# Adjacency-weighted masked attention over layer-normalised nodes with a residual sum

A Trainium2 kernel in raw Bass, and a series of changes to it. Each change is traced through the code, then its result is given.

The kernel first folds the weight matrices into `a_sb` and `vproj`, then streams 32 key and value tiles into SBUF in `value_phase`, projecting the values and taking maxima that set fp16 scales. `q_phase` normalises eight groups of four row tiles, applies Relu, projects them to queries, and splits queries, keys and values into high and low fp16 halves; the queries go through `q_scratch` in DRAM. `main_phase` handles 32 row blocks of eight 512-column chunks: TensorE forms scores in PSUM, ScalarE scales them and takes the exponential, VectorE multiplies by the adjacency and masks, and TensorE transposes the probabilities and multiplies them by the values, 10 and 11 chunks behind. `finish` divides by the softmax sum, and adds the residual row to which GpSimd has added the output bias. Every engine runs its own stream, peeled calls around a `Fori`, and hand-written semaphore counts order reads, writes and buffer reuse between engines.

## The inputs

The reference program's inputs, by name, type and shape:

~~~text
x: float32 [4096, 512]
adj: float32 [4096, 4096]
L0_gnn_key: float32 [4096, 512]
L0_gnn_value: float32 [4096, 512]
L0_gnn_Wq: float32 [512, 512]
L0_gnn_bq: float32 [512]
L0_gnn_Wk: float32 [512, 512]
L0_gnn_bk: float32 [512]
L0_gnn_Wv: float32 [512, 512]
L0_gnn_bv: float32 [512]
L0_gnn_Wm: float32 [512, 512]
L0_gnn_bm: float32 [512]
~~~

## The kernel

This version passes the check below.

~~~python
import concourse.bass as bass
from concourse import mybir
from contextlib import ExitStack
def adjacency_attention(
    nc: bass.Bass,
    x: bass.AP,
    adj: bass.AP,
    key: bass.AP,
    value: bass.AP,
    Wq: bass.AP,
    bq: bass.AP,
    Wk: bass.AP,
    bk: bass.AP,
    Wv: bass.AP,
    bv: bass.AP,
    Wm: bass.AP,
    bm: bass.AP,
    out: bass.AP,
):
    fp32 = mybir.dt.float32
    fp16 = mybir.dt.float16
    i32 = mybir.dt.int32
    ALU = mybir.AluOpType
    ACT = mybir.ActivationFunctionType
    AX = mybir.AxisListType
    N, D = x.shape
    P = 128
    NT = N // P
    DT = D // P
    NC = N // 512
    CT = 512 // P
    NS = NT // CT
    EPS = 1e-5
    LIMIT = 1e-5
    MASKED = -1e9
    INV_ROOT = 1.0 / float(N) ** 0.5
    TOP = 2.0 ** 14
    PSCALE = 2.0 ** 14
    HLAG = 10
    VLAG = 11
    q_scratch = nc.dram_tensor("q_scratch", [NT, P, DT, 2, P], fp16, kind="Internal").ap()
    ctx = ExitStack()
    with ctx:
        def sb(name, shape, dt=fp32):
            return ctx.enter_context(nc.sbuf_tensor(name, shape, dt))
        def sem(name):
            return ctx.enter_context(nc.semaphore(name))
        key_sb = sb("key_sb", [P, NT, D])
        v_sb = sb("v_sb", [P, NT + 1, D])
        k16 = key_sb[:, :, :].bitcast(fp16).rearrange("p t (h f m) -> p t h f m", h=2, f=DT)
        v16 = v_sb[:, :, :].bitcast(fp16).rearrange("p t (h d) -> p t h d", h=2)
        arena = sb("arena", [P, 16 * 1024])
        ident = sb("ident", [P, P])
        ones = sb("ones", [P, P])
        out_bias = sb("out_bias", [P, D])
        wq_bk = sb("wq_bk", [P, D])
        scrap = sb("scrap", [P, D])
        bm_row = sb("bm_row", [1, D])
        b_cols = sb("b_cols", [P, 3, DT])
        q_bias = sb("q_bias", [P, DT])
        c_all = sb("c_all", [P, NT])
        c_cur = sb("c_cur", [P, 2])
        bq_bk = sb("bq_bk", [P, 1])
        kmax = sb("kmax", [P, NT])
        vmax = sb("vmax", [P, NT])
        kv_max = sb("kv_max", [P, 2])
        kv_row = sb("kv_row", [1, 2])
        top3 = sb("top3", [P, 3])
        pow3 = sb("pow3", [P, 3])
        rec3 = sb("rec3", [P, 3])
        scale3 = sb("scale3", [P, 3])
        inv3 = sb("inv3", [P, 3])
        q_sq = sb("q_sq", [P, 4])
        inv_qk = sb("inv_qk", [P, 1])
        inv_qk0 = sb("inv_qk0", [P, 1])
        inv_pv = sb("inv_pv", [P, 1])
        stats = sb("stats", [P, CT, 6])
        meanvar = sb("meanvar", [P, CT, 2])
        ln = sb("ln", [P, 6, CT])
        c_raw = sb("c_raw", [P, CT])
        chunk_max = sb("chunk_max", [P, NC])
        neg_max = sb("neg_max", [P, 2])
        den = sb("den", [P, 2])
        rden = sb("rden", [P, 2])
        def kib(at, size, shape=None, **dims):
            view = arena[:, at * 256:(at + size) * 256]
            return view.rearrange(shape, **dims) if shape else view
        wq_sb = kib(0, 8, "p (t n) -> p t n", t=DT)
        wk_sb = kib(8, 8, "p (t n) -> p t n", t=DT)
        wv_sb = kib(16, 8, "p (t n) -> p t n", t=DT)
        wm_sb = kib(24, 8, "p (t n) -> p t n", t=DT)
        wmT = kib(40, 8, "p (t n) -> p t n", t=DT)
        vproj = kib(32, 8, "p (t n) -> p t n", t=DT)
        a_sb = kib(16, 8, "p (t n) -> p t n", t=DT)
        b_rep = kib(48, 6, "p (b t n) -> p b t n", b=3, t=DT)
        a_sq = kib(56, 8, "p (t n) -> p t n", t=DT)
        val_in = kib(24, 8, "p (s n) -> p s n", s=4)
        valT = kib(40, 4, "p (s n) -> p s n", s=2)
        x_in = [kib(24, 8, "p (r n) -> p r n", r=CT), kib(56, 8, "p (r n) -> p r n", r=CT)]
        hT = [kib(0, 8, "p (f n) -> p f n", f=DT), kib(8, 8, "p (f n) -> p f n", f=DT)]
        qT_f32 = kib(44, 4, "p (s n) -> p s n", s=2)
        q_stage = kib(48, 8).bitcast(fp16).rearrange("p (r f h n) -> p r f h n", r=CT, f=DT, h=2)
        probs = [kib(0, 16), kib(16, 16)]
        adj_half = [kib(32, 8), kib(40, 8)]
        pT = kib(48, 4).bitcast(fp16).rearrange("p (s h n) -> p s h n", s=2, h=2)
        qT = kib(52, 4).bitcast(fp16).rearrange("p (s f h n) -> p s f h n", s=2, f=DT, h=2)
        x_row = kib(56, 4, "p (s n) -> p s n", s=2)
        o_row = kib(60, 4, "p (s n) -> p s n", s=2)
        bank = [ctx.enter_context(nc.psum_tensor(f"bank{i}", [P, 512], fp32)) for i in range(8)]
        s_wm, s_wv, s_wq, s_wk, s_b = (sem(n) for n in ("s_wm", "s_wv", "s_wq", "s_wk", "s_b"))
        s_bm = sem("s_bm")
        s_id0 = sem("s_id0")
        s_const = sem("s_const")
        s_rep = sem("s_rep")
        s_wmT_ps = sem("s_wmT_ps")
        s_wmT = sem("s_wmT")
        s_vproj_ps = sem("s_vproj_ps")
        s_vproj = sem("s_vproj")
        s_a_ps = sem("s_a_ps")
        s_a = sem("s_a")
        s_asq = sem("s_asq")
        s_rows_ps = sem("s_rows_ps")
        s_rows = sem("s_rows")
        s_norm_ps = sem("s_norm_ps")
        s_bound2 = sem("s_bound2")
        s_bound = sem("s_bound")
        s_val = [sem(f"s_val{i}") for i in range(4)]
        s_key = [sem(f"s_key{i}") for i in range(4)]
        s_vtr = sem("s_vtr")
        s_valT = sem("s_valT")
        s_vmm = sem("s_vmm")
        s_v = sem("s_v")
        s_kread = sem("s_kread")
        s_vmax = sem("s_vmax")
        s_kvmax = sem("s_kvmax")
        s_kvT = sem("s_kvT")
        s_kvrow = sem("s_kvrow")
        s_kvall = sem("s_kvall")
        s_scales = sem("s_scales")
        s_dve = sem("s_dve")
        s_x = [sem(f"s_x{i}") for i in range(2)]
        s_var = sem("s_var")
        s_sqrt = sem("s_sqrt")
        s_lnc = sem("s_lnc")
        s_ln = [sem(f"s_ln{i}") for i in range(7)]
        s_scrap = sem("s_scrap")
        s_h = sem("s_h")
        s_c = sem("s_c")
        s_hT_ps = sem("s_hT_ps")
        s_hT = sem("s_hT")
        s_q_ps = sem("s_q_ps")
        s_q32 = sem("s_q32")
        s_qhi = sem("s_qhi")
        s_qlo = sem("s_qlo")
        s_qout = sem("s_qout")
        s_kT_ps = sem("s_kT_ps")
        s_khi = sem("s_khi")
        s_klo = sem("s_klo")
        s_vhi = sem("s_vhi")
        s_vlo = sem("s_vlo")
        s_adj = [sem(f"s_adj{i}") for i in range(2)]
        s_qT = [sem(f"s_qT{i}") for i in range(2)]
        s_xrow = [sem(f"s_xrow{i}") for i in range(2)]
        s_xb = sem("s_xb")
        s_ccur = sem("s_ccur")
        s_qk = sem("s_qk")
        s_score = sem("s_score")
        s_times = sem("s_times")
        s_abs = sem("s_abs")
        s_mask = sem("s_mask")
        s_masked = sem("s_masked")
        s_nmax = sem("s_nmax")
        s_exp = sem("s_exp")
        s_tr = sem("s_tr")
        s_phi = sem("s_phi")
        s_plo = sem("s_plo")
        s_pv = sem("s_pv")
        s_rd = sem("s_rd")
        s_rden = sem("s_rden")
        s_fin = sem("s_fin")
        s_out = [sem(f"s_out{i}") for i in range(2)]
        x_t = x.rearrange("(t p) d -> t p d", p=P)
        x_s = x.rearrange("(s r p) d -> s p r d", p=P, r=CT)
        key_t = key.rearrange("(t p) d -> t p d", p=P)
        val_t = value.rearrange("(t p) d -> t p d", p=P)
        adj_t = adj.rearrange("(t p) (h m) -> t h p m", p=P, h=2)
        out_t = out.rearrange("(t p) d -> t p d", p=P)
        def row(view, b):
            if isinstance(b, int):
                return view[b]
            rest = " ".join("bcdef"[:len(view.shape) - 2])
            return view[bass.ds(b, 1)].rearrange(f"o a {rest} -> (o a) {rest}")
        def col(view, b, n=1):
            return view[:, b:b + n] if isinstance(b, int) else view[:, bass.ds(b, n)]
        def tile_of(tensor, t):
            if isinstance(t, int):
                return tensor[:, t, :]
            return tensor[:, bass.ds(t, 1), :].rearrange("p o n -> p (o n)")
        def half_of(tensor, t, h):
            view = tensor[:, :, :].bitcast(fp16)
            if isinstance(t, int):
                return view[:, t, h * D:(h + 1) * D]
            return view[:, bass.ds(t, 1), h * D:(h + 1) * D].rearrange("p o n -> p (o n)")
        def value_phase(eng, tile):
            for r in range(4):
                tile(r, r, False)
            with eng.Fori(4, NT - 7, 4) as t:
                for r in range(4):
                    tile(t + r, r, False)
            for r in range(4):
                tile(NT - 4 + r, r, r == 3)
        def q_phase(eng, prepare, project):
            prepare(0, 0)
            prepare(1, 1)
            project(0, 0)
            with eng.Fori(1, NS - 2, 2) as s:
                prepare(s + 1, 0)
                project(s, 1)
                prepare(s + 2, 1)
                project(s + 1, 0)
            project(NS - 1, 1)
        def main_phase(eng, block):
            for b in range(4):
                block(b, b % 2)
            with eng.Fori(4, NT - 1, 2) as b:
                block(b, 0)
                block(b + 1, 1)
            block(NT, 0)
            block(NT + 1, 1)
        def lagged(b, c, lag):
            back = (lag - c + NC - 1) // NC if lag > c else 0
            blk, chunk = b - back, c - lag + back * NC
            if isinstance(b, int) and not 0 <= blk < NT:
                return None
            return blk, chunk, back
        block_ = ctx.enter_context(nc.Block())
        @block_.sync
        def _(sp):
            sp.dma_start(wm_sb, Wm.rearrange("(t p) n -> p t n", p=P)).then_inc(s_wm, 16)
            sp.dma_start(wv_sb, Wv.rearrange("(t p) n -> p t n", p=P)).then_inc(s_wv, 16)
            for i, b in enumerate((bq, bk)):
                sp.dma_start(b_cols[:, i, :], b.rearrange("(p t) -> p t", p=P)).then_inc(s_b, 16)
            sp.dma_start(b_cols[:, 2, :], bv.rearrange("(t p) -> p t", p=P), allow_slow_non_contiguous=True).then_inc(s_b, 16)
            sp.dma_start(bm_row[:, :], bm.rearrange("(o n) -> o n", o=1)).then_inc(s_bm, 16)
            sp.dma_start(wq_sb, Wq.rearrange("(p t) n -> p t n", p=P)).then_inc(s_wq, 16)
            sp.dma_start(wk_sb, Wk.rearrange("(p t) n -> p t n", p=P)).then_inc(s_wk, 16)
            sp.wait_ge(s_wmT_ps, DT)
            def load_tile(t, r, last):
                if not (isinstance(t, int) and t < 4):
                    sp.wait_ge(s_vtr, t - 3)
                sp.dma_start(val_in[:, r, :], row(val_t, t)).then_inc(s_val[r], 16)
                if not (isinstance(t, int) and t < 4):
                    sp.wait_ge(s_kread, t - 3)
                sp.dma_start(tile_of(key_sb, t), row(key_t, t)).then_inc(s_key[r], 16)
            value_phase(sp, load_tile)
            sp.wait_ge(s_vtr, NT)
            def load_x(s, par):
                if isinstance(s, int) and s == 1:
                    sp.wait_ge(s_norm_ps, 1)
                if not (isinstance(s, int) and s < 2):
                    sp.wait_ge(s_hT_ps, DT * (s - 1))
                    sp.wait_ge(s_c, s - 1)
                sp.dma_start(x_in[par], row(x_s, s)).then_inc(s_x[par], 16)
            def store_q(s, par):
                sp.wait_ge(s_qlo, DT * (s + 1))
                dst = q_scratch.rearrange("(s r) p f h n -> s p r (f h n)", r=CT)
                sp.dma_start(row(dst, s), q_stage.rearrange("p r f h n -> p r (f h n)")).then_inc(s_qout, 16)
            q_phase(sp, load_x, store_q)
            sp.wait_ge(s_qout, 16 * NS)
            sp.wait_ge(s_hT_ps, DT * NS)
            sp.wait_ge(s_c, NS)
            sp.wait_ge(s_q_ps, DT * NS)
            sp.wait_ge(s_qlo, DT * NS)
            def block(b, par):
                if not (isinstance(b, int) and b >= NT):
                    load(b, par)
                if not (isinstance(b, int) and b < 2):
                    sp.wait_ge(s_fin, b - 1)
                    sp.dma_start(row(out_t, b - 2), o_row[:, par, :]).then_inc(s_out[par], 16)
            def load(b, par):
                if not (isinstance(b, int) and b < 2):
                    sp.wait_ge(s_qk, NC * (b - 1))
                sp.dma_start(qT[:, par].rearrange("p f h n -> p (f h n)"),
                             row(q_scratch, b).rearrange("p f h n -> p (f h n)")).then_inc(s_qT[par], 16)
                for h in range(2):
                    if not (isinstance(b, int) and b < 1):
                        sp.wait_ge(s_masked, NC * (b - 1) + 4 * h + 4)
                    sp.dma_start(adj_half[h], row(adj_t[:, h], b)).then_inc(s_adj[h], 16)
                if not (isinstance(b, int) and b < 2):
                    sp.wait_ge(s_fin, b - 1)
                sp.dma_start(x_row[:, par, :], row(x_t, b)).then_inc(s_xrow[par], 16)
            main_phase(sp, block)
            for par in range(2):
                sp.wait_ge(s_out[par], 16 * (NT // 2))
        @block_.gpsimd
        def _(gp):
            nc.gpsimd.memset(ident[:, :], 0.0).then_inc(s_id0, 1)
            nc.gpsimd.memset(ones[:, :], 1.0).then_inc(s_const, 1)
            gp.wait_ge(s_id0, 1)
            nc.gpsimd.affine_select(out=ident[:, :], in_=ident[:, :], compare_op=ALU.not_equal, fill=1.0,
                                    base=0, pattern=[[-1, P]], channel_multiplier=1).then_inc(s_const, 1)
            gp.wait_ge(s_rows, 3)
            def block(b, par):
                if isinstance(b, int) and b >= NT:
                    return
                gp.wait_ge(s_xrow[par], 16 * (b // 2 + 1) if isinstance(b, int) else 8 * (b - par) + 16)
                nc.gpsimd.tensor_tensor(x_row[:, par, :], x_row[:, par, :], out_bias[:, :],
                                        ALU.add).then_inc(s_xb, 1)
            main_phase(gp, block)
        @block_.tensor
        def _(pe):
            pe.wait_ge(s_const, 2)
            pe.wait_ge(s_wm, 16)
            for i in range(DT):
                for j in range(DT):
                    last = nc.tensor.transpose(bank[i][:, j * P:(j + 1) * P], wm_sb[:, j, i * P:(i + 1) * P],
                                               ident[:, :])
                last.then_inc(s_wmT_ps, 1)
            pe.wait_ge(s_wv, 16)
            pe.wait_ge(s_wmT, DT)
            for d in range(DT):
                for i in range(DT):
                    last = nc.tensor.matmul(bank[4 + d][:, :], wv_sb[:, i, d * P:(d + 1) * P], wmT[:, i, :],
                                            start=(i == 0), stop=(i == DT - 1))
                last.then_inc(s_vproj_ps, 1)
            pe.wait_ge(s_wq, 16)
            pe.wait_ge(s_wk, 16)
            for e in range(DT):
                for j in range(DT):
                    last = nc.tensor.matmul(bank[e][:, :], wq_sb[:, j, e * P:(e + 1) * P], wk_sb[:, j, :],
                                            start=(j == 0), stop=(j == DT - 1))
                last.then_inc(s_a_ps, 1)
            pe.wait_ge(s_rep, 3)
            pe.wait_ge(s_vproj, DT)
            for j in range(DT):
                nc.tensor.matmul(bank[4][:, :], b_rep[:, 1, j, :], wq_sb[:, j, :], start=(j == 0), stop=(j == DT - 1))
            pe.wait_ge(s_bm, 16)
            for i in range(DT):
                nc.tensor.matmul(bank[5][:, :], b_rep[:, 2, i, :], wmT[:, i, :], start=(i == 0), stop=False)
            nc.tensor.matmul(bank[5][:, :], ones[0:1, :], bm_row[:, :], start=False, stop=True)
            for f in range(DT):
                for j in range(DT):
                    nc.tensor.matmul(bank[6][:, f:f + 1], wk_sb[:, j, f * P:(f + 1) * P], b_cols[:, 0, j:j + 1],
                                     start=(j == 0), stop=(j == DT - 1))
            for j in range(DT):
                nc.tensor.matmul(bank[6][:, DT:DT + 1], b_rep[:, 0, j, :], b_cols[:, 1, j:j + 1],
                                 start=(j == 0), stop=(j == DT - 1))
            for j in range(DT):
                last = nc.tensor.matmul(bank[7][:, :], b_rep[:, 0, j, :], wk_sb[:, j, :],
                                        start=(j == 0), stop=(j == DT - 1))
            last.then_inc(s_rows_ps, 1)
            pe.wait_ge(s_rows, 1)
            pe.wait_ge(s_asq, DT)
            for e in range(DT):
                last = nc.tensor.matmul(bank[4][:, :], ones[:, :], a_sq[:, e, :], start=(e == 0), stop=(e == DT - 1))
            last.then_inc(s_norm_ps, 1)
            pe.wait_ge(s_a, DT)
            def transpose_value(t, r):
                pe.wait_ge(s_val[r], 16 * (t // 4 + 1) if isinstance(t, int) else 4 * (t - r) + 16)
                if not (isinstance(t, int) and t < 2):
                    pe.wait_ge(s_valT, t - 1)
                for d in range(DT):
                    last = nc.tensor.transpose(bank[r % 2][:, d * P:(d + 1) * P],
                                               val_in[:, r, d * P:(d + 1) * P], ident[:, :])
                last.then_inc(s_vtr, 1)
            transpose_value(0, 0)
            def value_tile(t, r, last_one):
                if not last_one:
                    transpose_value(t + 1, (r + 1) % 4) if r < 3 else transpose_next(t)
                pe.wait_ge(s_valT, t + 1)
                if not (isinstance(t, int) and t < 2):
                    pe.wait_ge(s_v, t - 1)
                for d in range(DT):
                    last = nc.tensor.matmul(bank[2 + r % 2][:, :], valT[:, r % 2, d * P:(d + 1) * P],
                                            vproj[:, d, :], start=(d == 0), stop=(d == DT - 1))
                last.then_inc(s_vmm, 1)
            def transpose_next(t):
                transpose_value(t + 1, 0)
            value_phase(pe, value_tile)
            pe.wait_ge(s_kvmax, 1)
            pe.wait_ge(s_rows, 4)
            for i in range(2):
                last = nc.tensor.matmul(bank[6][0:1, i * P:(i + 1) * P], kv_max[:, i:i + 1], ident[:, :],
                                        start=True, stop=True)
            last.then_inc(s_kvT, 1)
            pe.wait_ge(s_kvrow, 1)
            nc.tensor.matmul(bank[6][:, 0:2], ones[0:1, :], kv_row[:, :], start=True, stop=True).then_inc(s_kvall, 1)
            pe.wait_ge(s_valT, NT)
            pe.wait_ge(s_v, NT)
            def prepare(s, par):
                pe.wait_ge(s_h, s + 1)
                for e in range(DT):
                    if not (isinstance(s, int) and s == 0 and e < 2):
                        pe.wait_ge(s_hT, DT * s + e - 1)
                    for r in range(CT):
                        last = nc.tensor.transpose(bank[e % 2][:, r * P:(r + 1) * P],
                                                   x_in[par][:, r, e * P:(e + 1) * P], ident[:, :])
                    last.then_inc(s_hT_ps, 1)
            def project(s, par):
                pe.wait_ge(s_hT, DT * (s + 1))
                for f in range(DT):
                    first = isinstance(s, int) and s == 0 and f < 2
                    if not first:
                        pe.wait_ge(s_q32, DT * s + f - 1)
                    for e in range(DT):
                        last = nc.tensor.matmul(bank[2 + f % 2][:, :], a_sb[:, e, f * P:(f + 1) * P],
                                                hT[par][:, e, :], start=(e == 0), stop=(e == DT - 1))
                    last.then_inc(s_q_ps, 1)
                    if not first:
                        pe.wait_ge(s_klo, DT * s + f - 1)
                    if isinstance(s, int) and s == 0:
                        pe.wait_ge(s_key[f], 16 * NS)
                    for d in range(DT):
                        src = tile_of(key_sb, s * CT + f)[:, d * P:(d + 1) * P]
                        last = nc.tensor.transpose(bank[4 + f % 2][:, d * P:(d + 1) * P], src, ident[:, :])
                    last.then_inc(s_kT_ps, 1)
            prepare(0, 0)
            prepare(1, 1)
            for s in range(NS):
                project(s, s % 2)
                if s + 2 < NS:
                    prepare(s + 2, s % 2)
            pe.wait_ge(s_klo, NT)
            pe.wait_ge(s_vlo, NT)
            pe.wait_ge(s_q32, NT)
            pe.wait_ge(s_hT, NT)
            def block(b, par):
                for c in range(NC):
                    if not (isinstance(b, int) and b >= NT):
                        if c == 0:
                            pe.wait_ge(s_qT[par], 16 * (b // 2 + 1) if isinstance(b, int) else 8 * (b - par) + 16)
                        if not (isinstance(b, int) and b == 0 and c < 4):
                            pe.wait_ge(s_score, NC * b + c - 3)
                        for i, (f, hq, hk) in enumerate([(f, *hh) for f in range(DT) for hh in ((0, 0), (0, 1), (1, 0))]):
                            last = nc.tensor.matmul(bank[c % 4][:, :], qT[:, par, f, hq, :],
                                                    k16[:, c * CT:(c + 1) * CT, hk, f, :],
                                                    start=(i == 0), stop=(i == 3 * DT - 1))
                        last.then_inc(s_qk, 1)
                    at = lagged(b, c, HLAG)
                    if at:
                        tb, tc, back = at
                        src = probs[(par + back) % 2]
                        if tc == 0:
                            pe.wait_ge(s_exp, tb + 1)
                        if not (isinstance(tb, int) and tb == 0 and tc < 2):
                            pe.wait_ge(s_plo, NC * tb + tc - 1)
                        for k in range(CT):
                            m = tc * CT + k
                            last = nc.tensor.transpose(bank[4 + tc % 2][:, k * P:(k + 1) * P],
                                                       src[:, m * P:(m + 1) * P], ident[:, :])
                        last.then_inc(s_tr, 1)
                    at = lagged(b, c, VLAG)
                    if at:
                        vb, vc, back = at
                        pe.wait_ge(s_plo, NC * vb + vc + 1)
                        if vc == 0 and not (isinstance(vb, int) and vb < 2):
                            pe.wait_ge(s_fin, vb - 1)
                        o = bank[6 + (par + back) % 2]
                        for k in range(CT):
                            m = vc * CT + k
                            for i, (hp, hv) in enumerate(((0, 0), (0, 1), (1, 0))):
                                last = nc.tensor.matmul(o[:, :], pT[:, vc % 2, hp, k * P:(k + 1) * P], v16[:, m, hv, :],
                                                        start=(m == 0 and i == 0), stop=(m == NT - 1 and i == 2))
                        last.then_inc(s_pv, 1)
            main_phase(pe, block)
        @block_.scalar
        def _(act):
            def copy_banks(first, dst, ready, done):
                for i in range(DT):
                    act.wait_ge(ready, i + 1)
                    nc.scalar.activation(dst[:, i, :], bank[first + i][:, :], ACT.Copy).then_inc(done, 1)
            copy_banks(0, wmT, s_wmT_ps, s_wmT)
            copy_banks(4, vproj, s_vproj_ps, s_vproj)
            act.wait_ge(s_vproj_ps, DT)
            copy_banks(0, a_sb, s_a_ps, s_a)
            for i in range(DT):
                act.wait_ge(s_a, i + 1)
                nc.scalar.activation(a_sq[:, i, :], a_sb[:, i, :], ACT.Square).then_inc(s_asq, 1)
            def value_tile(t, r, last_one):
                if not (isinstance(t, int) and t < 2):
                    act.wait_ge(s_vmm, t - 1)
                act.wait_ge(s_vtr, t + 1)
                nc.scalar.activation(valT[:, r % 2, :], bank[r % 2][:, :], ACT.Copy).then_inc(s_valT, 1)
                if not (isinstance(t, int) and t == 0):
                    prev = t - 1
                    act.wait_ge(s_vmm, t)
                    nc.scalar.activation(tile_of(v_sb, t), bank[2 + (r + 1) % 2][:, :], ACT.Copy).then_inc(s_v, 1)
                if last_one:
                    act.wait_ge(s_vmm, t + 1)
                    nc.scalar.activation(tile_of(v_sb, t + 1), bank[2 + r % 2][:, :], ACT.Copy).then_inc(s_v, 1)
            value_phase(act, value_tile)
            act.wait_ge(s_bound2, 1)
            nc.scalar.activation(top3[:, 2:3], q_sq[:, 0:1], ACT.Sqrt).then_inc(s_bound, 1)
            def prepare(s, par):
                act.wait_ge(s_var, s + 1)
                nc.scalar.activation(ln[:, 1, :], ln[:, 0, :], ACT.Sqrt).then_inc(s_sqrt, 1)
                act.wait_ge(s_lnc, s + 1)
                for r in range(CT):
                    last = nc.scalar.activation(x_in[par][:, r, :], x_in[par][:, r, :], ACT.Relu,
                                                scale=ln[:, 2, r:r + 1], bias=ln[:, 5, r:r + 1])
                last.then_inc(s_h, 1)
                if not (isinstance(s, int) and s < 2):
                    act.wait_ge(s_q_ps, DT * (s - 1))
                for e in range(DT):
                    act.wait_ge(s_hT_ps, DT * s + e + 1)
                    nc.scalar.activation(hT[par][:, e, :], bank[e % 2][:, :], ACT.Copy).then_inc(s_hT, 1)
            def project(s, par):
                if isinstance(s, int) and s == 0:
                    act.wait_ge(s_scales, 1)
                for f in range(DT):
                    act.wait_ge(s_q_ps, DT * s + f + 1)
                    if not (isinstance(s, int) and s == 0 and f < 2):
                        act.wait_ge(s_qlo, DT * s + f - 1)
                    nc.scalar.activation(qT_f32[:, f % 2, :], bank[2 + f % 2][:, :], ACT.Identity,
                                         scale=scale3[:, 2:3], bias=q_bias[:, f:f + 1]).then_inc(s_q32, 1)
                    act.wait_ge(s_kT_ps, DT * s + f + 1)
                    nc.scalar.activation(half_of(key_sb, CT * s + f, 0), bank[4 + f % 2][:, :], ACT.Copy,
                                         scale=scale3[:, 0:1]).then_inc(s_khi, 1)
                    if not (isinstance(s, int) and s == 0 and f == 0):
                        act.wait_ge(s_vlo, DT * s + f)
                    nc.scalar.activation(half_of(v_sb, CT * s + f, 0), tile_of(v_sb, CT * s + f + 1), ACT.Copy,
                                         scale=scale3[:, 1:2]).then_inc(s_vhi, 1)
            q_phase(act, prepare, project)
            act.wait_ge(s_q_ps, NT)
            def block(b, par):
                for c in range(NC):
                    if not (isinstance(b, int) and b >= NT):
                        act.wait_ge(s_qk, NC * b + c + 1)
                        if c == 0:
                            act.wait_ge(s_ccur, b + 1)
                        if not (isinstance(b, int) and b < 2):
                            act.wait_ge(s_tr, NC * b + c - 2 * NC + 1)
                        nc.scalar.activation(probs[par][:, c * 512:(c + 1) * 512], bank[c % 4][:, :], ACT.Identity,
                                             scale=inv_qk[:, 0:1], bias=c_cur[:, par:par + 1]).then_inc(s_score, 1)
                    if c == 0 and not (isinstance(b, int) and not 0 < b <= NT):
                        act.wait_ge(s_nmax, b)
                        if not (isinstance(b, int) and b < 3):
                            act.wait_ge(s_rd, b - 2)
                        nc.scalar.activation(probs[1 - par], probs[1 - par], ACT.Exp,
                                             bias=neg_max[:, 1 - par:2 - par], scale=1.0,
                                             accum_out=den[:, 1 - par:2 - par]).then_inc(s_exp, 1)
                    at = lagged(b, c, HLAG)
                    if at:
                        tb, tc, back = at
                        act.wait_ge(s_tr, NC * tb + tc + 1)
                        if not (isinstance(tb, int) and tb == 0 and tc < 2):
                            act.wait_ge(s_pv, NC * tb + tc - 1)
                        nc.scalar.activation(pT[:, tc % 2, 0, :], bank[4 + tc % 2][:, :], ACT.Copy,
                                             scale=PSCALE).then_inc(s_phi, 1)
                    if not (isinstance(b, int) and b >= NT):
                        act.wait_ge(s_times, NC * b + c + 1)
                        nc.scalar.activation(adj_half[c // 4][:, (c % 4) * 512:(c % 4 + 1) * 512],
                                             probs[par][:, c * 512:(c + 1) * 512], ACT.Abs).then_inc(s_abs, 1)
            main_phase(act, block)
        @block_.vector
        def _(dve):
            chain = [0]
            def link(ins):
                chain[0] += 1
                ins.then_inc(s_dve, 1)
                dve.wait_ge(s_dve, chain[0])
            dve.wait_ge(s_const, 2)
            dve.wait_ge(s_b, 48)
            for i in range(3):
                for j in range(DT):
                    last = nc.vector.tensor_scalar(b_rep[:, i, j, :], ones[:, :], b_cols[:, i, j:j + 1], None, ALU.mult)
                last.then_inc(s_rep, 1)
            dve.wait_ge(s_rows_ps, 1)
            nc.vector.tensor_copy(wq_bk[:, :], bank[4][:, :]).then_inc(s_rows, 1)
            nc.vector.tensor_copy(q_bias[:, :], bank[6][:, 0:DT]).then_inc(s_rows, 1)
            nc.vector.tensor_copy(out_bias[:, :], bank[5][:, :]).then_inc(s_rows, 1)
            nc.vector.tensor_copy(bq_bk[:, :], bank[6][:, DT:DT + 1]).then_inc(s_rows, 1)
            link(nc.vector.tensor_reduce(q_sq[:, 0:1], bank[7][:, :], axis=AX.X, op=ALU.max, apply_absolute_value=True))
            dve.wait_ge(s_norm_ps, 1)
            link(nc.vector.tensor_reduce(q_sq[:, 1:2], bank[4][:, :], axis=AX.X, op=ALU.max))
            link(nc.vector.tensor_tensor(q_sq[:, 2:3], q_sq[:, 0:1], q_sq[:, 0:1], ALU.mult))
            link(nc.vector.scalar_tensor_tensor(q_sq[:, 3:4], q_sq[:, 1:2], float(D), q_sq[:, 2:3], ALU.mult, ALU.add))
            nc.vector.tensor_scalar(q_sq[:, 0:1], q_sq[:, 3:4], 2.0, 1e-30, ALU.mult, ALU.max).then_inc(s_bound2, 1)
            def value_tile(t, r, last_one):
                dve.wait_ge(s_key[r], 16 * (t // 4 + 1) if isinstance(t, int) else 4 * (t - r) + 16)
                nc.vector.tensor_reduce(col(kmax, t), tile_of(key_sb, t), axis=AX.X, op=ALU.max,
                                        apply_absolute_value=True).then_inc(s_kread, 1)
                dve.wait_ge(s_v, t + 1)
                nc.vector.tensor_reduce(col(vmax, t), tile_of(v_sb, t + 1), axis=AX.X, op=ALU.max,
                                        apply_absolute_value=True).then_inc(s_vmax, 1)
            value_phase(dve, value_tile)
            dve.wait_ge(s_kread, NT)
            dve.wait_ge(s_vmax, NT)
            link(nc.vector.tensor_reduce(kv_max[:, 0:1], kmax[:, :], axis=AX.X, op=ALU.max))
            nc.vector.tensor_reduce(kv_max[:, 1:2], vmax[:, :], axis=AX.X, op=ALU.max).then_inc(s_kvmax, 1)
            dve.wait_ge(s_kvT, 1)
            nc.vector.tensor_reduce(kv_row[:, :], bank[6][0:1, 0:2 * P].rearrange("o (i p) -> o i p", i=2),
                                    axis=AX.X, op=ALU.max).then_inc(s_kvrow, 1)
            dve.wait_ge(s_kvall, 1)
            link(nc.vector.tensor_copy(top3[:, 0:2], bank[6][:, 0:2]))
            def prepare(s, par):
                dve.wait_ge(s_x[par], 16 * (s // 2 + 1) if isinstance(s, int) else 8 * (s - par) + 16)
                for r in range(CT):
                    last = nc.vector.bn_stats(stats[:, r, :], x_in[par][:, r, :])
                last.then_inc(s_ln[0], 1)
                dve.wait_ge(s_ln[0], s + 1)
                dve.nop(nofuse=True)
                for r in range(CT):
                    last = nc.vector.bn_aggr(meanvar[:, r, :], stats[:, r, :])
                last.then_inc(s_ln[1], 1)
                dve.wait_ge(s_ln[1], s + 1)
                nc.vector.tensor_scalar(ln[:, 0, :], meanvar[:, :, 1], EPS, None, ALU.add).then_inc(s_var, 1)
                dve.wait_ge(s_var, s + 1)
                dve.wait_ge(s_sqrt, s + 1)
                steps = [
                    lambda: nc.vector.reciprocal(ln[:, 2, :], ln[:, 1, :]),
                    lambda: nc.vector.tensor_tensor(ln[:, 3, :], ln[:, 2, :], ln[:, 2, :], ALU.mult),
                    lambda: nc.vector.tensor_tensor(ln[:, 4, :], ln[:, 3, :], ln[:, 0, :], ALU.mult),
                    lambda: nc.vector.tensor_scalar(ln[:, 3, :], ln[:, 4, :], -0.5, 1.5, ALU.mult, ALU.add),
                    lambda: nc.vector.tensor_tensor(ln[:, 2, :], ln[:, 2, :], ln[:, 3, :], ALU.mult),
                ]
                for i, step in enumerate(steps):
                    step().then_inc(s_ln[2 + i], 1)
                    dve.wait_ge(s_ln[2 + i], s + 1)
                nc.vector.scalar_tensor_tensor(ln[:, 5, :], meanvar[:, :, 0], -1.0, ln[:, 2, :],
                                               ALU.mult, ALU.mult).then_inc(s_lnc, 1)
                dve.wait_ge(s_h, s + 1)
                for r in range(CT):
                    last = nc.vector.tensor_tensor_reduce(out=scrap[:, :], in0=x_in[par][:, r, :], in1=wq_bk[:, :],
                                                          scale=1.0, scalar=0.0, op0=ALU.mult, op1=ALU.add,
                                                          accum_out=c_raw[:, r:r + 1])
                    last.then_inc(s_scrap, 1)
                    dve.wait_ge(s_scrap, CT * s + r + 1)
                nc.vector.tensor_scalar(col(c_all, CT * s, CT), c_raw[:, :], bq_bk[:, 0:1], INV_ROOT,
                                        ALU.add, ALU.mult).then_inc(s_c, 1)
            def project(s, par):
                if isinstance(s, int) and s == 0:
                    scales()
                for f in range(DT):
                    dve.wait_ge(s_q32, DT * s + f + 1)
                    if f == 0 and not (isinstance(s, int) and s == 0):
                        dve.wait_ge(s_qout, 16 * s)
                    wide = qT_f32[:, f % 2, :].rearrange("p (r n) -> p r n", r=CT)
                    nc.vector.tensor_copy(q_stage[:, :, f, 0, :], wide).then_inc(s_qhi, 1)
                    dve.wait_ge(s_khi, DT * s + f + 1)
                    nc.vector.scalar_tensor_tensor(half_of(key_sb, CT * s + f, 1), bank[4 + f % 2][:, :],
                                                   scale3[:, 0:1], half_of(key_sb, CT * s + f, 0),
                                                   ALU.mult, ALU.subtract).then_inc(s_klo, 1)
                    dve.wait_ge(s_qhi, DT * s + f + 1)
                    nc.vector.tensor_tensor(q_stage[:, :, f, 1, :], wide, q_stage[:, :, f, 0, :],
                                            ALU.subtract).then_inc(s_qlo, 1)
                    dve.wait_ge(s_vhi, DT * s + f + 1)
                    nc.vector.scalar_tensor_tensor(half_of(v_sb, CT * s + f, 1), tile_of(v_sb, CT * s + f + 1),
                                                   scale3[:, 1:2], half_of(v_sb, CT * s + f, 0),
                                                   ALU.mult, ALU.subtract).then_inc(s_vlo, 1)
            def scales():
                dve.wait_ge(s_bound, 1)
                link(nc.vector.tensor_scalar(top3[:, :], top3[:, :], 2.0 ** -50, None, ALU.max))
                link(nc.vector.tensor_scalar(pow3[:, :].bitcast(i32), top3[:, :].bitcast(i32), 0x7F800000, None,
                                             ALU.bitwise_and))
                link(nc.vector.reciprocal(rec3[:, :], pow3[:, :]))
                link(nc.vector.tensor_scalar(scale3[:, :], rec3[:, :], TOP, None, ALU.mult))
                link(nc.vector.tensor_scalar(inv3[:, :], pow3[:, :], 1.0 / TOP, None, ALU.mult))
                link(nc.vector.tensor_tensor(inv_qk0[:, :], inv3[:, 0:1], inv3[:, 2:3], ALU.mult))
                link(nc.vector.tensor_scalar(inv_qk[:, :], inv_qk0[:, :], INV_ROOT, None, ALU.mult))
                link(nc.vector.tensor_scalar(inv_pv[:, :], inv3[:, 1:2], 1.0 / PSCALE, None, ALU.mult))
                nc.vector.tensor_scalar(q_bias[:, :], q_bias[:, :], scale3[:, 2:3], None,
                                        ALU.mult).then_inc(s_scales, 1)
            q_phase(dve, prepare, project)
            dve.wait_ge(s_c, NS)
            def block(b, par):
                inside = not (isinstance(b, int) and b >= NT)
                if inside:
                    if not (isinstance(b, int) and b < 2):
                        dve.wait_ge(s_score, NC * (b - 1))
                    nc.vector.tensor_copy(c_cur[:, par:par + 1], col(c_all, b)).then_inc(s_ccur, 1)
                for c in range(NC):
                    chunk = probs[par][:, c * 512:(c + 1) * 512]
                    small = adj_half[c // 4][:, (c % 4) * 512:(c % 4 + 1) * 512]
                    if inside:
                        if c % 4 == 0:
                            dve.wait_ge(s_adj[c // 4], 16 * (b + 1))
                        dve.wait_ge(s_score, NC * b + c + 1)
                        nc.vector.tensor_tensor(chunk, chunk, small, ALU.mult).then_inc(s_times, 1)
                    at = lagged(b, c, HLAG)
                    if at:
                        tb, tc, back = at
                        dve.wait_ge(s_phi, NC * tb + tc + 1)
                        nc.vector.scalar_tensor_tensor(pT[:, tc % 2, 1, :], bank[4 + tc % 2][:, :], PSCALE,
                                                       pT[:, tc % 2, 0, :], ALU.mult, ALU.subtract).then_inc(s_plo, 1)
                    if inside:
                        dve.wait_ge(s_abs, NC * b + c + 1)
                        nc.vector.tensor_scalar(small, small, LIMIT, MASKED, ALU.is_lt, ALU.mult).then_inc(s_mask, 1)
                        dve.wait_ge(s_mask, NC * b + c + 1)
                        dve.nop(nofuse=True)
                        nc.vector.tensor_tensor_reduce(out=chunk, in0=chunk, in1=small, scale=1.0, scalar=-3.0e38,
                                                       op0=ALU.add, op1=ALU.max,
                                                       accum_out=chunk_max[:, c:c + 1]).then_inc(s_masked, 1)
                    if c == (VLAG + NC - 1) % NC + 1:
                        ob = b - 2
                        if not isinstance(b, int) or 0 <= ob < NT:
                            finish(ob, par)
                if inside:
                    dve.wait_ge(s_masked, NC * (b + 1))
                    nc.vector.tensor_reduce(neg_max[:, par:par + 1], chunk_max[:, :], axis=AX.X, op=ALU.max,
                                            negate=True).then_inc(s_nmax, 1)
            def finish(b, par):
                dve.wait_ge(s_exp, b + 1)
                nc.vector.reciprocal(rden[:, par:par + 1], den[:, par:par + 1]).then_inc(s_rd, 1)
                dve.wait_ge(s_rd, b + 1)
                nc.vector.tensor_scalar(rden[:, par:par + 1], rden[:, par:par + 1], inv_pv[:, 0:1], None,
                                        ALU.mult).then_inc(s_rden, 1)
                dve.wait_ge(s_rden, b + 1)
                dve.wait_ge(s_pv, NC * (b + 1))
                dve.wait_ge(s_xb, b + 1)
                if not (isinstance(b, int) and b < 2):
                    dve.wait_ge(s_out[par], 8 * (b - par))
                nc.vector.scalar_tensor_tensor(o_row[:, par, :], bank[6 + par][:, :], rden[:, par:par + 1],
                                               x_row[:, par, :], ALU.mult, ALU.add).then_inc(s_fin, 1)
            main_phase(dve, block)
_INS = ['x', 'adj', 'L0_gnn_key', 'L0_gnn_value', 'L0_gnn_Wq', 'L0_gnn_bq', 'L0_gnn_Wk', 'L0_gnn_bk',
        'L0_gnn_Wv', 'L0_gnn_bv', 'L0_gnn_Wm', 'L0_gnn_bm']
_OUTS = [((4096, 512), 'float32')]
def kernel(**inputs):
    import numpy as _np
    import concourse.bacc as _bacc
    from concourse import mybir as _mybir
    from concourse.bass_utils import run_bass_kernel_spmd as _run
    nc = _bacc.Bacc("TRN2", target_bir_lowering=False, num_devices=1)
    arrays, args = {}, []
    for name in _INS:
        a = _np.ascontiguousarray(inputs[name])
        arrays[f"in_{name}_dram"] = a
        args.append(nc.dram_tensor(f"in_{name}_dram", a.shape, _mybir.dt.from_np(a.dtype), kind="ExternalInput").ap())
    for i, (shape, dtype) in enumerate(_OUTS):
        dt = _mybir.dt.from_np(_np.dtype(dtype))
        args.append(nc.dram_tensor(f"out_{i}_dram", shape, dt, kind="ExternalOutput").ap())
    adjacency_attention(nc, *args)
    r = _run(nc, [arrays], core_ids=[0])
    got = tuple(r.results[0][f"out_{i}_dram"] for i in range(len(_OUTS)))
    return got[0]
~~~

## The check

Each version is built for the chip and then run in the instruction-level simulator with its race detector on. The run must end, and the outputs must be finite and agree with the reference within bounds. A version can fail by a data race (a PSUM bank conflict among them), a semaphore race, a deadlock, NaN or inf, wrong values, a read of memory that it has not written, or a refusal by the build. The simulator fills memory that was never written with NaN and refuses most reads of bytes that still belong to an earlier tile.

## Change 1, to the kernel above

~~~diff
--- before.py
+++ after.py
@@ -220,9 +220,9 @@
                 project(s + 1, 0)
             project(NS - 1, 1)
         def main_phase(eng, block):
-            for b in range(4):
-                block(b, b % 2)
-            with eng.Fori(4, NT - 1, 2) as b:
+            block(0, 0)
+            block(1, 1)
+            with eng.Fori(2, NT - 1, 2) as b:
                 block(b, 0)
                 block(b + 1, 1)
             block(NT, 0)
@@ -599,7 +599,7 @@
                     last = nc.vector.bn_stats(stats[:, r, :], x_in[par][:, r, :])
                 last.then_inc(s_ln[0], 1)
                 dve.wait_ge(s_ln[0], s + 1)
-                dve.nop(nofuse=True)
+                dve.nop()
                 for r in range(CT):
                     last = nc.vector.bn_aggr(meanvar[:, r, :], stats[:, r, :])
                 last.then_inc(s_ln[1], 1)
~~~

The change peels two blocks instead of four from `main_phase`, starts its `Fori` at 2, and drops `nofuse=True` from the nop before `bn_aggr` in `prepare`. Two things are to be checked: whether every wait count and `lagged` index computed from a loop register is right for blocks 2 and 3, and whether `bn_aggr` still reads `stats` only after `s_ln[0]` reaches `s + 1`.

`Fori(2, NT - 1, 2)` takes the 15 values 2 to 30, so with the two peeled calls blocks 0 to 31 each run once. For a register `b`, `lagged` never returns None. In block 2, `HLAG` gives chunks 6 and 7 of block 0 and 0 to 5 of block 1; `VLAG` gives 5 to 7 of block 0 and 0 to 4 of block 1. All of these exist.

Waits that integer guards skipped become counts of 0: `s_rd` at `b - 2` for block 2, `s_fin` at `vb - 1` with `vb` 1, and `s_out[par]` at `8 * (b - par)` in `finish` of blocks 0 and 1. `s_qT[par]` at `8 * (b - par) + 16` is 32 for blocks 2 and 3, two loads per parity.

Each `prepare` adds 1 to `s_ln[0]` on its fourth `bn_stats`, so the count is `s + 1`. The hold comes from `dve.wait_ge(s_ln[0], s + 1)`, whatever becomes of the nop. The `bn_aggr` instructions stand behind it in a queue that the Trainium skill's page "PSUM — Partial Sum Buffer" calls strict FIFO.

Verdict: it passes the check.

Result: the version passed the check.

## Change 2, on top of change 1

~~~diff
--- before.py
+++ after.py
@@ -579,7 +579,7 @@
             def value_tile(t, r, last_one):
                 dve.wait_ge(s_key[r], 16 * (t // 4 + 1) if isinstance(t, int) else 4 * (t - r) + 16)
                 nc.vector.tensor_reduce(col(kmax, t), tile_of(key_sb, t), axis=AX.X, op=ALU.max,
-                                        apply_absolute_value=True).then_inc(s_kread, 1)
+                                        apply_absolute_value=True).then_inc(s_vmax, 1)
                 dve.wait_ge(s_v, t + 1)
                 nc.vector.tensor_reduce(col(vmax, t), tile_of(v_sb, t + 1), axis=AX.X, op=ALU.max,
                                         apply_absolute_value=True).then_inc(s_vmax, 1)
@@ -599,7 +599,7 @@
                     last = nc.vector.bn_stats(stats[:, r, :], x_in[par][:, r, :])
                 last.then_inc(s_ln[0], 1)
                 dve.wait_ge(s_ln[0], s + 1)
-                dve.nop()
+                dve.nop(nofuse=True)
                 for r in range(CT):
                     last = nc.vector.bn_aggr(meanvar[:, r, :], stats[:, r, :])
                 last.then_inc(s_ln[1], 1)
~~~

The change makes the `kmax` reduction in `value_tile` increment `s_vmax` instead of `s_kread`, and restores `nofuse=True` on the nop before `bn_aggr`. Two things are to be checked: whether `s_kread` reaches the counts awaited in `load_tile` and before the `kv_max` reductions, and whether `s_vmax` at `NT` means that every column of `vmax` has been written.

In `load_tile` the sync engine skips its guards for tiles 0 to 3. At tile 4 it passes `sp.wait_ge(s_vtr, t - 3)`, loads `val_in`, and then waits for `s_kread` at 1. The `kmax` reduction, which was the increment of `s_kread`, now adds to `s_vmax`, so `s_kread` stays 0. The sync engine stops before loading key tile 4.

The vector engine finishes tiles 0 to 3 and waits for `s_key[0]` at 32, which needs that key load. TensorE transposes value tile 4 and then waits for `s_val[1]` at 32, the load of value tile 5, which lies behind the stopped wait. ScalarE waits for `s_vtr` at 6, which the transpose of value tile 5 would give. Every engine depends on the sync engine, and its semaphore has no source.

`s_vmax` now gains 2 per tile, so `NT` would be reached after 16 tiles with half the columns of `vmax` written. That second fault is not met, because the vector engine stops with `s_vmax` at 8, long before the `kv_max` reductions.

Verdict: it deadlocks.

Result: the version deadlocked.

~~~text
DeadlockException: Deadlock detected!
simulate(): machine quiescent with 8 timeline(s) still parked — deadlock:
  The program has branches, so an instruction said to be still to come may never run.
  Core 0: SP is stuck at I-4175 (FusedRegOps, just before kernel.py:254): s_kread (Sem133) is 0 and must be >= 1. Nothing found on this core adds to it.
  Core 0: ACT is stuck at I-2266 (Activation, kernel.py:483): s_vtr (Sem129) is 5 and must be >= 6. PE I-508 (Matmult, kernel.py:363) would add 1, but comes 4 instructions after I-504, where PE is stuck; 6 more instructions would add to it.
  Core 0: DVE is stuck at I-4234 (FusedRegOps, just before kernel.py:581): s_key0 (Sem125) is 16 and must be >= 32. SP I-89 (DMACopy, kernel.py:254) would add 16, but comes 1 instruction after I-4175, where SP is stuck; 1 more instruction would add to it.
[cut]
~~~

## Change 3, on top of change 1

This one passes the check and is taken as given; later changes start from it.

~~~diff
--- before.py
+++ after.py
@@ -599,7 +599,7 @@
                     last = nc.vector.bn_stats(stats[:, r, :], x_in[par][:, r, :])
                 last.then_inc(s_ln[0], 1)
                 dve.wait_ge(s_ln[0], s + 1)
-                dve.nop()
+                dve.nop(nofuse=True)
                 for r in range(CT):
                     last = nc.vector.bn_aggr(meanvar[:, r, :], stats[:, r, :])
                 last.then_inc(s_ln[1], 1)
~~~

## Change 4, on top of change 3

~~~diff
--- before.py
+++ after.py
@@ -599,7 +599,6 @@
                     last = nc.vector.bn_stats(stats[:, r, :], x_in[par][:, r, :])
                 last.then_inc(s_ln[0], 1)
                 dve.wait_ge(s_ln[0], s + 1)
-                dve.nop(nofuse=True)
                 for r in range(CT):
                     last = nc.vector.bn_aggr(meanvar[:, r, :], stats[:, r, :])
                 last.then_inc(s_ln[1], 1)
~~~

The change deletes the vector engine's nop between the wait on `s_ln[0]` and the `bn_aggr` loop in `prepare`. Two things are to be checked: whether the wait on `s_ln[0]` alone holds every `bn_aggr` of the loop until `stats` is written, and whether the single increment on the last `bn_stats` covers the writes of all `CT` `bn_stats` instructions.

With the nop gone, `dve.wait_ge(s_ln[0], s + 1)` directly precedes the first `bn_aggr`. Each `prepare` adds 1 to `s_ln[0]`, on its fourth `bn_stats`, and the calls run in order of `s`, so before that instruction completes the count is `s`, one short. The other three `bn_aggr` follow the first in VectorE's strict FIFO queue and cannot overtake it. The nop was a sequencer instruction that moved no data, so the ordering rests on the wait, which is unchanged.

The four `bn_stats` write four separate slices of `stats`, and only the last carries `.then_inc(s_ln[0], 1)`. The Trainium skill's page "VectorE: DVE Perf Modes" says that the pipe flush after an op does not make a same-engine read safe, while a semaphore or one intervening DVE op removes the stale read. Slices 0 to 2 have the fourth `bn_stats` and the semaphore between write and read; slice 3 has the semaphore, raised by its own writer. Every slice is therefore written before its `bn_aggr` reads it.

Verdict: it passes the check.

Result: the version passed the check.
